# A change to a kernel

A Trainium2 kernel in raw Bass. Each change is traced through the code before it is run; then its result is given, and at the end why.

## The inputs

The reference program's inputs, by name, type and shape:

~~~text
L0_attn_X: float32 [2, 1024, 128]
L0_attn_Wq: float32 [8, 8]
L0_attn_Wk: float32 [8, 8]
L0_attn_Wv: float32 [8, 8]
L0_attn_Wo: float32 [128, 128]
L0_attn_bo: float32 [128]
L0_ffn_w_gate: float32 [128, 8]
L0_ffn_b_gate: float32 [8]
L0_ffn_W1: float32 [8, 128, 512]
L0_ffn_b1: float32 [8, 512]
L0_ffn_W2: float32 [8, 512, 128]
L0_ffn_b2: float32 [8, 128]
L1_attn_W_attn: float32 [128, 384]
L1_attn_b_attn: float32 [384]
L1_attn_W_proj: float32 [128, 128]
L1_attn_b_proj: float32 [128]
L1_attn_bias_table: float32 [32, 16]
L1_ffn_W_gate: float32 [128, 8]
L1_ffn_b_gate: float32 [8]
L1_ffn_W1: float32 [8, 128, 128]
L1_ffn_b1: float32 [8, 128]
L1_ffn_W2: float32 [8, 128, 128]
L1_ffn_b2: float32 [8, 128]
L2_attn_Wq: float32 [128, 128]
L2_attn_bq: float32 [128]
L2_attn_Wk: float32 [128, 128]
L2_attn_bk: float32 [128]
L2_attn_Wv: float32 [128, 128]
L2_attn_bv: float32 [128]
L2_attn_Wo: float32 [128, 128]
L2_attn_bo: float32 [128]
L2_ffn_w_gate: float32 [352, 128]
L2_ffn_w_up: float32 [352, 128]
L2_ffn_w_down: float32 [128, 352]
L3_attn_ln_w: float32 [128]
L3_attn_ln_b: float32 [128]
L3_attn_Wh: float32 [128, 512]
L3_attn_bh: float32 [512]
L3_attn_Wqk: float32 [128, 128]
L3_attn_bqk: float32 [128]
L3_attn_qk_w: float32 [4, 128]
L3_attn_qk_b: float32 [4, 128]
L3_attn_rel_table: float32 [32]
L3_attn_Wout: float32 [256, 128]
L3_attn_bout: float32 [128]
L3_ffn_attn_mask: bool [512, 512]
L3_ffn_Wg: float32 [128, 16]
L3_ffn_Wq: float32 [16, 128, 64]
L3_ffn_bq: float32 [16, 64]
L3_ffn_Wkv: float32 [16, 128, 128]
L3_ffn_bkv: float32 [16, 128]
L3_ffn_Wo: float32 [16, 64, 128]
L3_ffn_bo: float32 [128]
L3_ffn_ln_g: float32 [128]
L3_ffn_ln_b: float32 [128]
~~~

## The kernel

This version passes the check below. Parts that the changes do not touch are left out, as marked.

~~~python
from contextlib import ExitStack
import numpy as np
import concourse.bass as bass
from concourse import mybir
F32 = mybir.dt.float32
BF16 = mybir.dt.bfloat16
I32 = mybir.dt.int32
ALU = mybir.AluOpType
ACT = mybir.ActivationFunctionType
AX = mybir.AxisListType
P = 128
BATCH = 2
SEQ = 1024
TOK = BATCH * SEQ
NT = TOK // P
# ... lines 16 to 31 left out
class Order:
    def __init__(self, nc, ctx, eng, name):
        self.eng, self.sem, self.n, self.base = eng, nc.alloc_semaphore(name), 0, None
    def done(self, ins):
        self.n += 1
        ins.then_inc(self.sem, 1)
    def settle(self):
        if self.base is None:
            self.eng.wait_ge(self.sem, self.n)
        else:
            self.eng.wait_ge(self.sem, self.base + self.n)
    def step(self, ins):
        self.done(ins)
        self.settle()
    def enter(self, index, per_turn):
        self.start, self.turn, self.base = self.n, per_turn, index * per_turn
    def leave(self, turns):
        assert self.n - self.start == self.turn, (self.n - self.start, self.turn)
        self.n, self.base = self.start + self.turn * turns, None
def rows_bcast(ap, parts):
    return ap.rearrange("(a n) -> a n", a=1).to_broadcast([parts, ap.shape[0]])
def column(ap):
    return ap.rearrange("(n a) -> n a", a=1)
def norm_phase(nc, S, name):
    with nc.cleanup_on_exit(), ExitStack() as ctx:
        sb = lambda n, s, d=F32: ctx.enter_context(nc.sbuf_tensor(f"{name}_{n}", s, d))
        sem = lambda n: nc.alloc_semaphore(f"{name}_{n}")
# ... lines 59 to 64 left out
        var_ready, std_ready, xn_ready, turned, copied = (
            sem(n) for n in ("var_ready", "std_ready", "xn_ready", "turned", "copied"))
        block = ctx.enter_context(nc.Block())
        @block.vector
        def _(dve):
            own = Order(nc, ctx, dve, f"{name}_dve")
# ... lines 71 to 78 left out
            own.step(nc.vector.reciprocal(rstd[:], std[:]))
            for t in range(NT):
                nc.vector.tensor_scalar(S.xn[:, t, :], S.x[:, t, :], mv[:, t, 0:1], rstd[:, t:t + 1],
                                        ALU.subtract, ALU.mult).then_inc(xn_ready, 1)
        @block.scalar
        def _(act):
            act.wait_ge(var_ready, 1)
            nc.scalar.activation(std[:], mv[:, :, 1], ACT.Sqrt, bias=eps[:]).then_inc(std_ready, 1)
            for g in range(NT // 4):
                act.wait_ge(turned, g + 1)
                nc.scalar.copy(S.xnT[:, g * 512:(g + 1) * 512],
                               tp[:, g].rearrange("p a b -> p (a b)")).then_inc(copied, 1)
            act.wait_ge(copied, NT // 4)
        @block.tensor
        def _(pe):
            for g in range(NT // 4):
                pe.wait_ge(xn_ready, 4 * g + 4)
                for t in range(4 * g, 4 * g + 4):
                    last = nc.tensor.transpose(tp[:, g, t % 4, :], S.xn[:, t, :], S.ident[:])
                last.then_inc(turned, 1)
def split_phase(nc, S, name, layer):
    with nc.cleanup_on_exit(), ExitStack() as ctx:
        sb = lambda n, s, d=F32: ctx.enter_context(nc.sbuf_tensor(f"{name}_{n}", s, d))
        sem = lambda n: nc.alloc_semaphore(f"{name}_{n}")
# ... lines 103 to 108 left out
        scores_in, evac, split, v_ready, v_done, v_filled = (
            sem(n) for n in ("proj", "evac", "split", "v_proj", "v_evac", "v_filled"))
        stored = [sem(f"stored{s}") for s in range(2)]
# ... lines 112 to 130 left out
        def _(act):
            own = Order(nc, ctx, act, f"{name}_act")
# ... lines 133 to 145 left out
        def _(dve):
            own = Order(nc, ctx, dve, f"{name}_dve")
            for i, (b, side) in enumerate(jobs):
                s = i % 2
                dve.wait_ge(evac, i + 1)
                if i >= 2:
                    dve.wait_ge(stored[s], 16 * NP_ * (i // 2))
                f, r = full[:, s, :], rest[:, s, :]
                own.step(nc.vector.tensor_copy(parts[:, s, 0, :], f))
                own.step(nc.vector.tensor_tensor(r, f, parts[:, s, 0, :], ALU.subtract))
                own.step(nc.vector.tensor_copy(parts[:, s, 1, :], r))
                nc.vector.tensor_tensor(parts[:, s, 2, :], r, parts[:, s, 1, :],
                                        ALU.subtract).then_inc(split, 1)
            dve.wait_ge(v_filled, 2)
            for t in range(NT):
                dve.wait_ge(v_ready, t + 1)
                dst = v[:, t // BT, :, t % BT, 0:HD]
                src = pv[:, t % 2, 0:P].rearrange("p (h d) -> p h d", h=HEADS)
                if layer == 0:
                    nc.vector.tensor_copy(dst, src).then_inc(v_done, 1)
                else:
                    nc.vector.tensor_tensor(dst, src, S.bv[:].rearrange("p (h d) -> p h d", h=HEADS),
                                            ALU.add).then_inc(v_done, 1)
        @block.gpsimd
        def _(pool):
            nc.gpsimd.memset(S.vo[:, 1:, :], 0.0).then_inc(v_filled, 1)
            pool.wait_ge(v_filled, 1)
            nc.gpsimd.memset(v[:, :, :, :, HD:HD + 1], 1.0).then_inc(v_filled, 1)
        @block.sync
        def _(sp):
            for i, (b, side) in enumerate(jobs):
                sp.wait_ge(split, i + 1)
                for n, pair in enumerate(PAIRS):
                    sp.dma_start(S.stack[b, :, n, side, :], parts[:, i % 2, pair[side], :]
# ... lines 180 to 186 stand in the diff
    LATE, TURN = uses.index("late"), uses.index("turn")
    LEAD = 8
    PAIR_END = [uses.index((pr, BT - 1, 1)) + 1 for pr in range(2)]
    groups = [(h, kt) for h in range(2) for kt in range(4 * h + 4 if causal else BT)]
    lows = [max(kt * P - 512 * h, 0) if causal else 0 for h, kt in groups]
    widths = np.array([512 - lo for lo in lows])
    share = [round(float(c)) for c in np.cumsum(widths) * USES / widths.sum()]
    share = [b - a for a, b in zip([0] + share, share)]
    G = len(groups)
    STEPS = QUAD * G
    NE = 3
    A_DMA, B_DMA = (96, 144) if causal else (64, 80)
    assert USES % 2 == 0 and G % 2 == 0 and sum(share) == USES
    with nc.cleanup_on_exit(), ExitStack() as ctx:
        sb = lambda n, s, d=F32: ctx.enter_context(nc.sbuf_tensor(f"{name}_{n}", s, d))
        sem = lambda n: nc.alloc_semaphore(f"{name}_{n}")
        slot_v = sb("slot_v", [P, 2, QUAD, BT, VW])
        if causal:
            bias_a = sb("bias_a", [P, QUAD, NEAR], BF16)
# ... lines 206 to 211 stand in the diff
        acc = ctx.enter_context(nc.psum_tensor(f"{name}_acc", [P, 512], F32))
        a_loaded = [sem(f"a_loaded{pr}") for pr in range(2)]
        b_loaded = [sem(f"b_loaded{buf}") for buf in range(2)]
        rows_loaded = [sem(f"rows_loaded{pr}") for pr in range(2)]
        zeroed, late_loaded, m_full, m_empty, part_ready, e_full, p_full, p_empty, acc_empty = (
            sem(n) for n in ("zeroed", "late_loaded", "m_full", "m_empty", "part_ready",
                             "e_full", "p_full", "p_empty", "acc_empty"))
        block = ctx.enter_context(nc.Block())
        a_src = S.stack_heads.rearrange("(q pr jj) r (s t) -> pr jj s q r t", pr=2, jj=2, s=2)
        b_src = S.stack_heads.rearrange("(q pr jj) r (s t) -> jj s q r pr t", pr=2, jj=2, s=2)
        @block.sync
        def _(sp):
            def load_a(q, pr):
                for jj in range(2):
                    for s, dst in enumerate((S.a_still[64 * jj:64 * jj + ROWS, pr, jj, :],
                                             S.a_moving[64 * jj:64 * jj + ROWS, pr, :])):
                        sp.dma_start(dst, a_src[pr, jj, s][bass.ds(q, 1)].rearrange("o r t -> (o r) t")
                                     ).then_inc(a_loaded[pr], 16)
                    if causal:
                        sp.dma_start(bias_a[:, 2 * pr + jj, :], S.hankel(q * QUAD + (2 * pr + jj), 0)
                                     ).then_inc(a_loaded[pr], 16)
            def load_b(q, buf):
                for jj in range(2):
                    for s, dst in enumerate((S.b_moving[64 * jj:64 * jj + ROWS, buf],
                                             S.b_still[64 * jj:64 * jj + ROWS, buf, :, jj, :])):
                        sp.dma_start(dst, b_src[jj, s][bass.ds(q, 1)].rearrange("o r pr t -> (o r) pr t")
                                     ).then_inc(b_loaded[buf], 16)
                sp.dma_start(slot_v[:, buf].rearrange("p j t c -> p (j t c)"),
                             S.vo[:, bass.ds(q + 1, 1), :].rearrange("p o c -> p (o c)")).then_inc(b_loaded[buf], 16)
                if causal:
                    for j in range(QUAD):
                        sp.dma_start(bias_b[:, buf, j], S.hankel(q * QUAD + j, None)).then_inc(b_loaded[buf], 16)
            def load_rows(pr, buf):
# ... lines 245 to 276 left out
        def _(pool):
            for dst, src in loads:
                pool.dma_start(dst, src).then_inc(late_loaded, 16)
            if loads:
                pool.wait_ge(late_loaded, 16 * len(loads))
        @block.tensor
        def _(pe):
# ... lines 284 to 286 left out
            def a_use(q, use):
# ... lines 288 to 295 left out
                width = (qt + 1) * P if causal else SEQ
                for h in range(2):
# ... lines 298 to 300 left out
                    near = [kt for kt in (qt - 1, qt) if causal and 4 * h <= kt < 4 * h + 4]
# ... lines 302 to 308 left out
            def scores(q, g, j, buf):
# ... lines 310 to 315 left out
                step = q * STEPS + s
                pe.wait_ge(p_full, step + (NE if s == 0 and (STEPS - 1) % NE == 0 else 1))
                lo = lows[g]
                near = [qt for qt in (kt, kt + 1) if causal and 4 * h <= qt < 4 * h + 4]
# ... lines 320 to 322 left out
                if near:
                    a, b = (near[0] - kt) * P, (near[-1] + 1 - kt) * P
                    at = near[0] * P - 512 * h
                    for part in range(PARTS):
                        last = nc.tensor.matmul(ebank[:, s % NE, at:at + b - a], S.anti[:],
                                                bias_b[:, buf, j, part, a:b], start=False, stop=part == PARTS - 1)
# ... lines 329 to 392 left out
                        nc.scalar.activation(probs[:, g % 2, j, lows[g]:512], ebank[:, s % NE, lows[g]:512],
                                             ACT.Exp).then_inc(p_full, 1)
                copy_out(u, 1)
        @block.vector
        def _(dve):
            dve.sem_inc(m_empty, 2)
            nc.vector.memset(negmax[:], 0.0).then_inc(zeroed, 1)
            dve.wait_ge(zeroed, 1)
            def split(index, number, loads, bank, pr):
                dve.wait_ge(m_full, index)
                if loads is not None:
                    dve.wait_ge(rows_loaded[pr], loads)
                src = mbank[0:2 * BT, bank, 0:P]
                nc.vector.tensor_copy(mparts[:, pr, 0, :], src).then_inc(part_ready, 1)
                dve.wait_ge(part_ready, number)
                nc.vector.tensor_tensor(mparts[:, pr, 1, :], src, mparts[:, pr, 0, :],
                                        ALU.subtract).then_inc(m_empty, 1)
            def quad(q, loaded, earlier):
                for use, what in enumerate(uses):
                    index = q * USES + (use + 1)
                    if what == "late":
                        split(index, q * 2 + 1, q * 64 - 64 if earlier else None, use % 2, 1)
                    elif what == "turn":
                        split(index, q * 2 + 2, q * 64 if loaded else None, use % 2, 0)
                    else:
                        pr, qt, jj = what
                        dve.wait_ge(m_full, index)
                        at = jj * BT + qt
                        nc.vector.tensor_reduce(negmax[:, pr, at:at + 1],
                                                mbank[:, use % 2, 0:(qt + 1) * P if causal else SEQ],
                                                AX.X, ALU.max, negate=True).then_inc(m_empty, 1)
            quad(0, False, False)
            quad(1, True, False)
# ... lines 426 to 431 stand in the diff
        sb = lambda n, s, d=F32: ctx.enter_context(nc.sbuf_tensor(f"{name}_{n}", s, d))
        sem = lambda n: nc.alloc_semaphore(f"{name}_{n}")
        y = sb("y", [P, 2, P])
        yT = sb("yT", [P, 2, P])
        rden = sb("rden", [P, 2, HEADS])
        den = sb("den", [P, 2, HEADS])
        xb = sb("xb", [P, NT, P])
        op = ctx.enter_context(nc.psum_tensor(f"{name}_op", [P, 2, 512], F32))
        tp = ctx.enter_context(nc.psum_tensor(f"{name}_tp", [P, 2, 512], F32))
        pr = ctx.enter_context(nc.psum_tensor(f"{name}_pr", [P, 2, 512], F32))
        o_turned, r_ready, y_ready, y_turned, copied, product, added, biased, den_ready = (
            sem(n) for n in ("o_turned", "r_ready", "y_ready", "y_turned", "copied", "product", "added", "biased",
                             "den_ready"))
        block = ctx.enter_context(nc.Block())
        @block.tensor
        def _(pe):
            for i in range(NT + 2):
                if i < NT:
                    if i >= 2:
                        pe.wait_ge(y_ready, i - 1)
                    if linear:
                        last = nc.tensor.matmul(op[:, i % 2, 0:P + HEADS], linear[0][:, i * P:(i + 1) * P],
                                                linear[1][:, i // BT, :], start=True, stop=True)
                    for q in range(0 if linear else BQ):
                        last = nc.tensor.transpose(
                            op[:, i % 2, q * P:(q + 1) * P],
                            S.vo[:, i // BT * BQ + q, i % BT * P:(i % BT + 1) * P], S.ident[:])
                    last.then_inc(o_turned, 1)
                t = i - 1
                if 0 <= t < NT:
                    pe.wait_ge(y_ready, t + 1)
                    if t >= 2:
                        pe.wait_ge(copied, t - 1)
                    nc.tensor.transpose(tp[:, t % 2, 0:P], y[:, t % 2, :], S.ident[:]).then_inc(y_turned, 1)
                t = i - 2
                if t >= 0:
                    pe.wait_ge(copied, t + 1)
                    if t >= 2:
                        pe.wait_ge(added, t - 1)
# ... lines 471 to 473 left out
        def _(dve):
            nc.vector.tensor_tensor(xb[:], S.x[:], bias.unsqueeze(1).to_broadcast([P, NT, P]),
                                    ALU.add).then_inc(biased, 1)
            dve.wait_ge(biased, 1)
            for i in range(NT + 2):
# ... lines 479 to 497 left out
                if t >= 0:
                    dve.wait_ge(product, t + 1)
                    nc.vector.tensor_tensor(S.x[:, t, :], pr[:, t % 2, 0:P], xb[:, t, :],
                                            ALU.add).then_inc(added, 1)
        @block.scalar
        def _(act):
            for t in range(NT):
# ... lines 505 to 507 left out
                nc.scalar.copy(yT[:, t % 2, :], tp[:, t % 2, 0:P]).then_inc(copied, 1)
            act.wait_ge(copied, NT)
def moe_phase(nc, S, name, top, w_gate, gate_bias, w1, b1, w2, b2):
    MC = w2.shape[2]
    CH = 512
    HB = 4
    E = EXPERTS
    with nc.cleanup_on_exit(), ExitStack() as ctx:
        sb = lambda n, s, d=F32: ctx.enter_context(nc.sbuf_tensor(f"{name}_{n}", s, d))
        sem = lambda n: nc.alloc_semaphore(f"{name}_{n}")
# ... lines 518 to 529 left out
        wb_loaded = [sem(f"wb_loaded{i}") for i in range(4)]
        gated, shifted, exped, w_ready, w_turned, wT_ready, w_stored, wE_loaded, b2_full, h_full, h_done, y_full, y_empty, summed, summed_start, turned, added = (
            sem(n) for n in ("gated", "shifted", "exped", "w_ready", "w_turned", "wT_ready", "w_stored",
                             "wE_loaded", "b2_full", "h_full", "h_done", "y_full", "y_empty", "summed",
                             "summed_start", "turned", "added"))
        block = ctx.enter_context(nc.Block())
        @block.tensor
        def _(pe):
# ... lines 538 to 568 left out
            for t in range(NT):
                if t >= HB:
                    pe.wait_ge(added, t - HB + 1)
                nc.tensor.matmul(hp[:, t % HB, 0:P], wE[:, t * P:(t + 1) * P], b2, start=True, stop=False)
                nc.tensor.matmul(hp[:, t % HB, 0:P], total[:, t * P:(t + 1) * P], S.ident[:],
                                 start=False, stop=True).then_inc(turned, 1)
# ... lines 575 to 608 left out
        def _(dve):
            own = Order(nc, ctx, dve, f"{name}_dve")
            logit3 = logit[:]
            def row_max(i, src):
                own.step(nc.vector.tensor_reduce(mx[:, i, :], src[:], AX.X, ALU.max))
                return mx[:, i, :].unsqueeze(2).to_broadcast([P, NT, E])
            def best(i, src, out):
                m = row_max(i, src)
                own.step(nc.vector.tensor_tensor(tie[:], src[:], m, ALU.is_ge))
                own.step(nc.vector.tensor_tensor(tie[:], tie[:], S.falling[:].unsqueeze(1).to_broadcast([P, NT, E]),
                                                 ALU.mult))
                m = row_max(i + 1, tie)
                own.step(nc.vector.tensor_tensor(out[:], tie[:], m, ALU.is_equal))
            dve.wait_ge(gated, 1)
            own.step(nc.vector.tensor_tensor(logit3, gp[:, 0:NT * E].rearrange("p (t e) -> p t e", e=E),
                                             gate_bias.unsqueeze(1).to_broadcast([P, NT, E]), ALU.add))
            if top == 1:
# ... lines 626 to 629 left out
                own.step(nc.vector.tensor_reduce(mx[:, 3, :], expo[:], AX.X, ALU.add))
                own.step(nc.vector.reciprocal(mx[:, 4, :], mx[:, 3, :]))
                own.step(nc.vector.tensor_tensor(left[:], expo[:],
                                                 mx[:, 4, :].unsqueeze(2).to_broadcast([P, NT, E]), ALU.mult))
                nc.vector.tensor_tensor(w[:], left[:], pick[:], ALU.mult).then_inc(w_ready, 1)
            else:
                best(0, logit, pick)
                own.step(nc.vector.scalar_tensor_tensor(left[:], pick[:], -3e38, logit3, ALU.mult, ALU.add))
                best(2, left, pick2)
                own.step(nc.vector.tensor_tensor(pick[:], pick[:], pick2[:], ALU.add))
# ... lines 640 to 645 left out
            with dve.Fori(0, TOK // CH) as c:
                for e in range(E):
# ... lines 648 to 654 left out
                    part = total[:, bass.ds(c * CH, CH)]
                    nc.vector.tensor_tensor(part, part, prod[:, e % 2, :], ALU.add).then_inc(summed, 1)
            for t in range(NT):
                dve.wait_ge(turned, t + 1)
                nc.vector.tensor_tensor(S.x[:, t, :], hp[:, t % HB, 0:P], S.x[:, t, :], ALU.add).then_inc(added, 1)
def linear_phase(nc, S, name, qT, state):
    with nc.cleanup_on_exit(), ExitStack() as ctx:
        sb = lambda n, s, d=F32: ctx.enter_context(nc.sbuf_tensor(f"{name}_{n}", s, d))
        sem = lambda n: nc.alloc_semaphore(f"{name}_{n}")
# ... lines 664 to 671 left out
        proj, z_ready, low_ready, exp_ready, act_ready, v_proj, v_ready, kv_ready = (
            sem(n) for n in ("proj", "z_ready", "low_ready", "exp_ready", "act_ready", "v_proj", "v_ready",
                             "kv_ready"))
        G = NT // 4
# ... lines 676 to 714 left out
        def _(dve):
            own = Order(nc, ctx, dve, f"{name}_dve")
            nc.vector.memset(v[:, :, P:P + 1], 1.0).then_inc(v_ready, 1)
            def front(i):
# ... lines 719 to 722 left out
                if i < G:
                    nc.vector.tensor_scalar(z[:, i % 2, :], ps[:, i % 2, :], S.b2col[:, 0:1], None,
                                            ALU.add).then_inc(z_ready, 1)
                else:
                    nc.vector.tensor_tensor(z[:, i % 2, :].rearrange("p (t c) -> p t c", c=P),
                                            ps[:, i % 2, :].rearrange("p (t c) -> p t c", c=P),
                                            S.b_row[:, 3, :].unsqueeze(1).to_broadcast([P, 4, P]),
                                            ALU.add).then_inc(z_ready, 1)
                dve.wait_ge(z_ready, i + 1)
                nc.vector.tensor_scalar(low[:, i % 2, :], z[:, i % 2, :], 0.0, None, ALU.min).then_inc(low_ready, 1)
            def back(i):
# ... lines 734 to 737 left out
                nc.vector.scalar_tensor_tensor(dst, z[:, i % 2, :], 0.0, expo[:, i % 2, :], ALU.max,
                                               ALU.add).then_inc(act_ready, 1)
            for i in range(2 * G):
                front(i)
                if i:
                    back(i - 1)
            back(2 * G - 1)
            for g in range(G):
                dve.wait_ge(v_proj, g + 1)
                nc.vector.tensor_tensor(v[:, 4 * g:4 * g + 4, 0:P],
                                        pv[:, g % 2, :].rearrange("p (t c) -> p t c", c=P),
                                        S.b_row[:, 4, :].unsqueeze(1).to_broadcast([P, 4, P]),
                                        ALU.add).then_inc(v_ready, 1)
            for b in range(BATCH):
                dve.wait_ge(kv_ready, b + 1)
                own.done(nc.vector.tensor_tensor(state[:, b, 0:P], kv[:, b, 0:P], S.same_head[:], ALU.mult))
                own.done(nc.vector.tensor_tensor(state[:, b, P:P + HEADS], S.head_of[:],
                                                 kv[:, b, P:P + 1].to_broadcast([P, HEADS]), ALU.mult))
            own.settle()
FP4 = 16
def fp4_steps(nc, own, src, out, blocks, tmp):
    V = nc.vector
    n = blocks * FP4
    wide = lambda a: a.rearrange("p (b k) -> p b k", k=FP4)
    spread = lambda a: a.unsqueeze(2).to_broadcast([P, blocks, FP4])
    u, magic = tmp["u"][:, 0:n], tmp["magic"][:, 0:n]
    inv, big = tmp["inv"][:, 0:blocks], tmp["big"][:, 0:blocks]
    own.step(V.tensor_reduce(big, wide(src), AX.X, ALU.max, apply_absolute_value=True))
    own.step(V.tensor_scalar(big, big, 1.0 / 6.0, 1e-12, ALU.mult, ALU.max))
    own.step(V.reciprocal(inv, big))
    own.step(V.tensor_scalar(inv, inv, 1.0 - 2.0 ** -22, None, ALU.mult))
    own.step(V.tensor_tensor(wide(u), wide(src), spread(inv), ALU.mult))
    own.step(V.tensor_scalar(magic.bitcast(I32), u.bitcast(I32), 0x7F800000, None, ALU.bitwise_and))
    own.step(V.tensor_scalar(magic, magic, 1.0, 1.5 * 2.0 ** 22, ALU.max, ALU.mult))
    own.step(V.tensor_tensor(u, u, magic, ALU.add))
    own.step(V.tensor_tensor(u, u, magic, ALU.subtract))
    return V.tensor_tensor(wide(out), wide(u), spread(big), ALU.mult)
# ... lines 775 to 787 stand in the diff
        xqT = sb("xqT", [P, TOK])
        sil = sb("sil", [P, 2, F])
        h = sb("h", [P, 2, G * F])
        hq = sb("hq", [P, 2, G * F])
        hT = sb("hT", [P, 2, 3, P])
        tmp = {n: sb(n, [P, NT * P]) for n in ("u", "magic")}
        tmp.update({n: sb(n, [P, NT * P // FP4]) for n in ("inv", "big")})
# ... lines 795 to 807 stand in the diff
                                               S.ident[:])
                last.then_inc(turned, 1)
            pe.wait_ge(copied, 1)
# ... lines 811 to 818 stand in the diff
                                               xq[:, (4 * i + t) * P:(4 * i + t + 1) * P], S.ident[:])
                last.then_inc(turned, 1)
            pe.wait_ge(copied, 3 + NT // 4)
            for i in range(NT + 2 * G):
                if i < NT:
                    if i >= 2:
                        pe.wait_ge(h_ready, i - 1)
                    for side in range(2):
                        last = nc.tensor.matmul(ps[:, i % 2, side, 0:F], xqT[:, i * P:(i + 1) * P],
                                                wgu[:, side, 0:F], start=True, stop=True)
                    last.then_inc(gu, 1)
                t = i - 2 * G
                if t >= 0:
                    pe.wait_ge(hq_ready, t // G + 1)
                    if t >= 2:
                        pe.wait_ge(h_copied, t - 1)
                    for j, (at, w) in enumerate(FC):
                        o = (t % G) * F + at
                        last = nc.tensor.transpose(tp[0:w, t % 2, j * P:(j + 1) * P],
                                                   hq[:, t // G % 2, o:o + w], S.ident[:])
                    last.then_inc(h_turned, 1)
                    pe.wait_ge(h_copied, t + 1)
                    if t >= 2:
                        pe.wait_ge(added, t - 1)
                    for j, (at, w) in enumerate(FC):
                        last = nc.tensor.matmul(po[:, t % 2, 0:P], hT[0:w, t % 2, j, :], wd[0:w, j, :],
                                                start=j == 0, stop=j == 2)
                    last.then_inc(down, 1)
        @block.scalar
        def _(act):
            for i in range(2):
                act.wait_ge(turned, i + 1)
                nc.scalar.copy(wgu[:, i, :], tp[:, i, 0:3 * P]).then_inc(copied, 1)
            act.wait_ge(turned, 3)
            nc.scalar.copy(wd[0:FC[2][1], :, :].rearrange("p j c -> p (j c)"), tp[0:FC[2][1], 0, 0:3 * P])
            nc.scalar.copy(wd[FC[2][1]:P, 0:2, :].rearrange("p j c -> p (j c)"),
                           tp[FC[2][1]:P, 0, 0:2 * P]).then_inc(copied, 1)
            for i in range(NT // 4):
                act.wait_ge(turned, 4 + i)
                nc.scalar.copy(xqT[:, i * 512:(i + 1) * 512], tp[:, (i + 1) % 2, :]).then_inc(copied, 1)
            for i in range(NT + 2 * G):
                if i < NT:
                    act.wait_ge(gu, i + 1)
                    if i >= 2:
                        act.wait_ge(h_ready, i - 1)
                    nc.scalar.activation(sil[:, i % 2, :], ps[:, i % 2, 0, 0:F], ACT.Silu).then_inc(siluted, 1)
                t = i - 2 * G
                if t >= 0:
                    act.wait_ge(h_turned, t + 1)
                    if t >= 2:
                        act.wait_ge(down, t - 1)
                    nc.scalar.copy(hT[0:FC[2][1], t % 2, :, :].rearrange("p j c -> p (j c)"),
                                   tp[0:FC[2][1], t % 2, 0:3 * P])
                    nc.scalar.copy(hT[FC[2][1]:P, t % 2, 0:2, :].rearrange("p j c -> p (j c)"),
                                   tp[FC[2][1]:P, t % 2, 0:2 * P]).then_inc(h_copied, 1)
            act.wait_ge(h_copied, NT)
# ... lines 875 to 884 stand in the diff
            for g in range(NG):
                for t in range(G * g, G * g + G):
                    dve.wait_ge(siluted, t + 1)
                    if g >= 2:
# ... lines 889 to 903 stand in the diff
def renorm_phase(nc, S, name):
    with nc.cleanup_on_exit(), ExitStack() as ctx:
        sb = lambda n, s, d=F32: ctx.enter_context(nc.sbuf_tensor(f"{name}_{n}", s, d))
        sem = lambda n: nc.alloc_semaphore(f"{name}_{n}")
        stats = sb("stats", [P, NT, 6])
        mv = sb("mv", [P, NT, 2])
        std = sb("std", [P, NT])
        rstd = sb("rstd", [P, NT])
        eps = sb("eps", [P, 1])
        z = sb("z", [P, NT, P])
        zw = sb("zw", [P, NT, P])
        zg = sb("zg", [P, NT, P])
        tp = ctx.enter_context(nc.psum_tensor(f"{name}_tp", [P, 4, 4, P], F32))
        var_ready, std_ready, z_ready, zw_ready, side, turned, copied = (
            sem(n) for n in ("var_ready", "std_ready", "z_ready", "zw_ready", "side", "turned", "copied"))
        block = ctx.enter_context(nc.Block())
        row = lambda i: S.row3[:, i, :].unsqueeze(1).to_broadcast([P, 4, P])
        @block.vector
        def _(dve):
            own = Order(nc, ctx, dve, f"{name}_dve")
            own.done(nc.vector.memset(eps[:], LN_EPS))
            for t in range(NT):
                own.done(nc.vector.bn_stats(stats[:, t, :], S.xn[:, t, :]))
            own.settle()
            for t in range(NT):
                last = nc.vector.bn_aggr(mv[:, t, :], stats[:, t, :])
            last.then_inc(var_ready, 1)
            dve.wait_ge(std_ready, 1)
            own.step(nc.vector.reciprocal(rstd[:], std[:]))
            for t in range(NT):
                nc.vector.tensor_scalar(z[:, t, :], S.xn[:, t, :], mv[:, t, 0:1], rstd[:, t:t + 1],
                                        ALU.subtract, ALU.mult).then_inc(z_ready, 1)
            for g in range(NT // 4):
                s = slice(4 * g, 4 * g + 4)
                dve.wait_ge(z_ready, 4 * g + 4)
                own.step(nc.vector.tensor_tensor(zw[:, s], z[:, s], row(0), ALU.mult))
                nc.vector.tensor_tensor(zw[:, s], zw[:, s], row(1), ALU.add).then_inc(zw_ready, 1)
            for g in range(NT // 4):
                s = slice(4 * g, 4 * g + 4)
                dve.wait_ge(side, 3 * g + 3)
                own.step(nc.vector.tensor_tensor(S.x[:, s], S.x[:, s], S.xn[:, s], ALU.add))
                own.step(nc.vector.tensor_tensor(S.x[:, s], S.x[:, s], zg[:, s], ALU.add))
        @block.gpsimd
        def _(pool):
            for g in range(NT // 4):
                s = slice(4 * g, 4 * g + 4)
                pool.wait_ge(z_ready, 4 * g + 4)
                for i, op in ((2, ALU.mult), (3, ALU.add), (4, ALU.add)):
# ... lines 952 to 955 left out
        def _(act):
            act.wait_ge(var_ready, 1)
            nc.scalar.activation(std[:], mv[:, :, 1], ACT.Sqrt, bias=eps[:]).then_inc(std_ready, 1)
            for g in range(NT // 4):
                act.wait_ge(turned, g + 1)
                nc.scalar.copy(S.xnT[:, g * 512:(g + 1) * 512],
                               tp[:, g].rearrange("p a b -> p (a b)")).then_inc(copied, 1)
            act.wait_ge(copied, NT // 4)
        @block.tensor
        def _(pe):
            for g in range(NT // 4):
# ... lines 967 to 969 left out
                last.then_inc(turned, 1)
def gau_phase(nc, S, name):
    with nc.cleanup_on_exit(), ExitStack() as ctx:
        sb = lambda n, s, d=F32: ctx.enter_context(nc.sbuf_tensor(f"{name}_{n}", s, d))
        sem = lambda n: nc.alloc_semaphore(f"{name}_{n}")
# ... lines 975 to 994 left out
        (row_full, row_ready, row_stored, rev_loaded, rev_full, bias_ready, h_full, pre_ready, hv_ready, qk_full, qk_ready,
         aff_ready, kt_full, kt_ready, a_full, parts_ready, a_ready, st_full, st_ready, o_full, gated_ready, g_full,
         gT_ready, p_full, added) = (
            sem(n) for n in ("row_full", "row_ready", "row_stored", "rev_loaded", "rev_full", "bias_ready", "h_full",
                             "pre_ready", "hv_ready", "qk_full", "qk_ready", "aff_ready", "kt_full", "kt_ready",
                             "a_full", "parts_ready", "a_ready", "st_full", "st_ready", "o_full", "gated_ready",
                             "g_full", "gT_ready", "p_full", "added"))
        G = NT // 4
# ... lines 1003 to 1011 left out
        def _(pe):
# ... lines 1013 to 1063 left out
            def project(t):
                pe.wait_ge(gated_ready, t + 1)
                if t >= 2:
                    pe.wait_ge(gT_ready, t - 1)
                    pe.wait_ge(added, t - 1)
# ... lines 1069 to 1113 left out
        def _(dve):
            own = Order(nc, ctx, dve, f"{name}_dve")
            dve.wait_ge(row_full, 1)
            nc.vector.tensor_copy(row[:], po[0:1, 0:2 * P]).then_inc(row_ready, 1)
            for g in range(G):
                dve.wait_ge(qk_ready, g + 1)
                for dst, i in affine:
                    nc.vector.tensor_scalar(dst[:, g * 512:(g + 1) * 512], qk[:, g % 2, :], S.aff3[:, i:i + 1],
                                            S.aff3[:, 4 + i:5 + i], ALU.mult, ALU.add).then_inc(aff_ready, 1)
            for t in range(NT):
# ... lines 1124 to 1126 left out
                nc.vector.tensor_tensor(pre[:, t % 2, :], ps[:, t % 2, :], S.bh3[:], ALU.add).then_inc(pre_ready, 1)
            dve.wait_ge(rev_full, 1)
            own.step(nc.vector.tensor_tensor(biasT[:], po[:, 0:P], S.quad_mask[:, 0, :], ALU.mult))
            nc.vector.tensor_tensor(biasT[:], biasT[:], S.quad_mask[:, 1, :], ALU.add).then_inc(bias_ready, 1)
            dve.wait_ge(bias_ready, 1)
            def weights(t):
                s = t % 2
                dve.wait_ge(a_full, t + 1)
                own.done(nc.vector.tensor_tensor(sim[:, s, :], pa[:, s, 0:P], biasT[:], ALU.add))
                own.step(nc.vector.tensor_tensor(lin[:, s, :], pa[:, s, P:2 * P], S.lin_mask[:], ALU.mult))
                own.step(nc.vector.scalar_tensor_tensor(sq[:, s, :], sim[:, s, :], 0.0, sim[:, s, :], ALU.max,
# ... lines 1138 to 1140 left out
                nc.vector.tensor_tensor(amat[:, s, :], sq[:, s, :], lin[:, s, :], ALU.add).then_inc(a_ready, 1)
            def add(t):
                dve.wait_ge(p_full, t + 1)
                nc.vector.tensor_tensor(S.x[:, t, :], pg[:, t % 2, HIDDEN:HIDDEN + P], S.x[:, t, :],
                                        ALU.add).then_inc(added, 1)
            weights(0)
            for t in range(NT + 1):
                if t + 1 < NT:
                    weights(t + 1)
# ... lines 1150 to 1155 left out
                if t:
                    add(t - 1)
# ... lines 1158 to 1184 left out
def setup_phase(nc, S, I):
    with nc.cleanup_on_exit(), ExitStack() as ctx:
        sb = lambda n, s, d=F32: ctx.enter_context(nc.sbuf_tensor(f"setup_{n}", s, d))
        sem = lambda n: nc.alloc_semaphore(f"setup_{n}")
# ... lines 1189 to 1200 left out
        consts, first, blocks, blocked, rest, zeroed, ones_set, ones_loaded, turned, copied, stored, rel_ready = (
            sem(n) for n in ("consts", "first", "blocks", "blocked", "rest", "zeroed", "ones_set",
                             "ones_loaded", "turned", "copied", "stored", "rel"))
# ... lines 1204 to 1216 left out
        late = [
# ... lines 1218 to 1251 left out
            (S.wfp[:, 6 * P:6 * P + 352], I["L2_ffn_w_down"]),
        ]
        for i, n in enumerate(("L2_ffn_w_gate", "L2_ffn_w_up")):
            late += [(S.wfp[:, (3 * i + j) * P:(3 * i + j + 1) * P], I[n][j * P:(j + 1) * P]) for j in range(2)]
            late.append((S.wfp[0:352 - 2 * P, (3 * i + 2) * P:(3 * i + 3) * P], I[n][2 * P:352]))
        S.late = late
        @block.sync
        def _(sp):
# ... lines 1260 to 1264 left out
            for i, n in enumerate(small_names):
                sp.dma_start(tall[:, i, :], bass.AP(I[n].tensor, I[n].offset, [[0, HEADS], [HD, HD], [1, HD]])
                             ).then_inc(blocks, 16)
# ... lines 1268 to 1270 left out
            sp.wait_ge(blocks, 48)
# ... lines 1272 to 1293 left out
        def _(dve):
            nc.vector.memset(S.b_still[:], 0.0).then_inc(zeroed, 1)
            for i in range(2):
                nc.vector.memset(S.wfp[352 - 2 * P:P, (3 * i + 2) * P:(3 * i + 3) * P], 0.0)
# ... lines 1298 to 1301 left out
            dve.wait_ge(blocks, 48)
# ... lines 1303 to 1309 left out
            dve.wait_ge(turned, 1)
# ... lines 1311 to 1319 left out
            dve.wait_ge(turned, 2)
            nc.vector.tensor_copy(S.wt0[:], ps[:, 1:4, 0:P])
            nc.vector.tensor_copy(S.wot[:], ps[:, 4:8, 0:P]).then_inc(copied, 1)
            dve.wait_ge(turned, 3)
# ... lines 1324 to 1329 left out
            nc.vector.tensor_copy(S.wot4[:], ps[:, 0, 0:P]).then_inc(copied, 1)
            dve.wait_ge(copied, 2)
        @block.tensor
        def _(pe):
            pe.wait_ge(consts, 64)
            pe.wait_ge(rel_ready, 1)
            nc.tensor.matmul(ps[0:HEADS, 0, 0:W], rel[:], table[:], start=True, stop=True).then_inc(turned, 1)
# ... lines 1337 to 1342 left out
            last.then_inc(turned, 1)
# ... lines 1344 to 1346 left out
            nc.tensor.transpose(ps[:, 0, P:P + 5 * EXPERTS], b1[:], S.ident[0:5 * EXPERTS, 0:5 * EXPERTS]
                                ).then_inc(turned, 1)
def network(nc, I, out, layers=(0, 1, 2, 3)):
    with ExitStack() as ctx:
        sb = lambda n, s, d=F32: ctx.enter_context(nc.sbuf_tensor(n, s, d))
        S = Store()
        S.x = sb("x", [P, NT, P])
        S.xn = sb("xn", [P, NT, P])
        S.xnT = sb("xnT", [P, TOK])
        S.ident = sb("ident", [P, P])
        S.anti32 = sb("anti32", [P, P])
        S.anti = sb("anti", [P, P], BF16)
        S.b_row = sb("b_row", [P, 6, P])
        S.b2col = sb("b2col", [P, 1])
        S.same_head = sb("same_head", [P, P])
        S.head_of = sb("head_of", [P, HEADS])
        S.wfp = sb("wfp", [P, 6 * P + 352])
        S.bqk_raw = sb("bqk_raw", [P, 2])
        S.bqk = sb("bqk", [P, 2])
        S.wt0 = sb("wt0", [P, 3, P])
        S.wot = sb("wot", [P, 4, P])
        S.wot4 = sb("wot4", [P, P])
        S.gate_w = sb("gate_w", [P, 2, EXPERTS])
        S.gate_b = sb("gate_b", [P, 2, EXPERTS])
        S.falling = sb("falling", [P, EXPERTS])
        S.b1 = sb("b1", [P, 5 * EXPERTS])
        S.b2_0 = sb("b2_0", [EXPERTS, P])
        S.b2_1 = sb("b2_1", [EXPERTS, P])
        S.w_dram = nc.dram_tensor("w_rows", (EXPERTS, TOK), F32).ap()
        S.quad_mask = sb("quad_mask", [P, 2, P])
        S.lin_mask = sb("lin_mask", [P, P])
        S.table3 = sb("table3", [BUCKETS, 2 * P])
        S.rel3 = sb("rel3", [BUCKETS, 1])
        S.wh3 = sb("wh3", [P, 4 * P])
        S.wqk3 = sb("wqk3", [P, P])
        S.wo3 = sb("wo3", [P, 2, P])
        S.bh3 = sb("bh3", [P, 4 * P])
        S.col3 = sb("col3", [P, 1])
        S.row3 = sb("row3", [P, 5, P])
        S.aff3 = sb("aff3", [P, 8])
        S.row3_dram = nc.dram_tensor("row3_dram", (1, 2 * P), F32).ap()
        S.bv = S.b_row[:, 2, :]
        stack = nc.dram_tensor("stack", (BATCH, P, NP_, 2, SEQ), BF16)
        S.trow = nc.dram_tensor("trow", (BATCH * HEADS, PARTS, P + NEAR), BF16)
        S.stack = stack.ap()
        S.stack_heads = S.stack.rearrange("b (h d) n s t -> (b h) (d n) (s t)", h=HEADS)
        def hankel(n, part):
            at = S.trow.ap()[bass.ds(n, 1)].offset
            W = P + NEAR
            if part is None:
                return bass.AP(S.trow, at, [[1, P], [W, PARTS], [1, NEAR]])
            return bass.AP(S.trow, at, [[1, P], [1, NEAR]])
        S.hankel = hankel
        first_half = ctx.enter_context(ExitStack())
        early = lambda n, s, d=F32: first_half.enter_context(nc.sbuf_tensor(n, s, d))
        S.vo = early("vo", [P, NQUAD + 1, SEQ])
        S.a_still = early("a_still", [P, 2, 2, SEQ], BF16)
        S.a_moving = early("a_moving", [P, 2, SEQ], BF16)
        S.b_still = early("b_still", [P, 2, 2, 2, SEQ], BF16)
        S.b_moving = early("b_moving", [P, 2, 2, SEQ], BF16)
        S.wa1 = early("wa1", [P, 3 * P])
        S.wp1 = early("wp1", [P, P])
        S.w1_0 = early("w1_0", [P, EXPERTS, 4 * P])
        S.w2_0 = early("w2_0", [P, EXPERTS, 4, P])
        S.w1_1 = early("w1_1", [P, EXPERTS, P])
        S.w2_1 = early("w2_1", [P, EXPERTS, 1, P])
        S.wqk = [[S.wt0[:, 0, :], S.wt0[:, 1, :]], [S.wa1[:, 0:P], S.wa1[:, P:2 * P]]]
        S.wv = [S.wt0[:, 2, :], S.wa1[:, 2 * P:3 * P]]
        setup_phase(nc, S, I)
        if 0 in layers:
            norm_phase(nc, S, "n0")
            split_phase(nc, S, "s0", 0)
            attention_phase(nc, S, "a0", False, S.late)
            project_phase(nc, S, "p0", S.wot[:, 0, :], S.b_row[:, 0, :])
            moe_phase(nc, S, "m0", 1, S.gate_w[:, 0, :], S.gate_b[:, 0, :], S.w1_0, S.b1[:, 0:4 * EXPERTS],
                      S.w2_0, S.b2_0[:])
# ... lines 1423 to 1429 stand in the diff
        first_half.close()
        if 2 in layers:
            norm_phase(nc, S, "n2")
            with nc.sbuf_tensor("q2T", [P, TOK], F32) as qT, nc.sbuf_tensor("state", [P, BATCH, P + HEADS], F32) as st:
                linear_phase(nc, S, "l2", qT, st)
                project_phase(nc, S, "p2", S.wot4[:], S.b_row[:, 5, :], linear=(qT, st))
            fp4_phase(nc, S, "f2")
        if 3 in layers:
            norm_phase(nc, S, "n3")
            renorm_phase(nc, S, "r3")
            gau_phase(nc, S, "g3")
        with nc.semaphore("written") as written, nc.Block() as block:
            @block.sync
            def _(sp):
                sp.dma_start(out.rearrange("b (t p) c -> p (b t) c", p=P), S.x[:]).then_inc(written, 16)
                sp.wait_ge(written, 16)
LAYERS = (0, 1, 2, 3)
def kernel(**inputs):
    import concourse.bacc as bacc
    from concourse.bass_utils import run_bass_kernel_spmd
    nc = bacc.Bacc("TRN2", target_bir_lowering=False, num_devices=1)
    arrays, args = {}, {}
    given = dict(inputs)
    given.pop("L3_ffn_attn_mask")
    given["ident"] = np.eye(P, dtype=np.float32)
    given["anti"] = np.ascontiguousarray(np.eye(P, dtype=np.float32)[::-1])
    given["buckets"] = buckets()
    given["buckets3"] = buckets3()
    given["quad_mask"], given["lin_mask"] = group_masks()
    given["head_of"] = np.ascontiguousarray(np.repeat(np.eye(HEADS, dtype=np.float32), HD, axis=0))
    given["same_head"] = np.ascontiguousarray(np.kron(np.eye(HEADS), np.ones((HD, HD))).astype(np.float32))
    for name, value in given.items():
        a = np.ascontiguousarray(value)
        arrays[f"in_{name}"] = a
        args[name] = nc.dram_tensor(f"in_{name}", a.shape, mybir.dt.from_np(a.dtype), kind="ExternalInput").ap()
# ... lines 1465 to 1468 left out
~~~

## The check

Each version is built for the chip and then run in the instruction-level simulator with its race detector on. The run must end, and the outputs must be finite and agree with the reference within bounds. A version can fail by a data race, a semaphore race, a deadlock, NaN or inf, wrong values, a read of memory that it has not written, or a refusal by the build. The simulator fills memory that was never written with NaN and refuses most reads of bytes that still belong to an earlier tile.

## Change 1, to the kernel above

~~~diff
--- before.py
+++ after.py
@@ -180,7 +180,7 @@
                                  ).then_inc(stored[i % 2], 16)
             for s in range(2):
                 sp.wait_ge(stored[s], 16 * NP_ * (len(jobs) // 2))
-def attention_phase(nc, S, name, causal, loads=()):
+def attention_phase(nc, S, name, causal, loads=(), weights=None):
     units = [(pr, qt, jj) for pr in range(2) for qt in range(BT) for jj in range(2)]
     uses = units[:2] + ["late"] + units[2:18] + ["turn"] + units[18:]
     USES = len(uses)
@@ -206,6 +206,10 @@
             bias_b = sb("bias_b", [P, 2, QUAD, PARTS, NEAR], BF16)
         probs = sb("probs", [P, 2, QUAD, 512])
         negmax = sb("negmax", [P, 2, 2 * BT])
+        if weights is not None:
+            blocks = weights.shape[1] // FP4 // 2
+            fp4_tmp = {n: sb(n, [P, blocks * FP4]) for n in ("u", "magic")}
+            fp4_tmp.update({n: sb(n, [P, blocks]) for n in ("inv", "big")})
         mparts = sb("mparts", [2 * BT, 2, 2, P], BF16)
         mbank = ctx.enter_context(nc.psum_tensor(f"{name}_mbank", [P, 2, SEQ], F32))
         ebank = ctx.enter_context(nc.psum_tensor(f"{name}_ebank", [P, NE, 512], F32))
@@ -426,6 +430,11 @@
             with dve.Fori(2, NQUAD) as u:
                 quad(u, True, True)
             split(NQUAD * USES + 1, NQUAD * 2 + 1, NQUAD * 64 - 64, 0, 1)
+            if weights is not None:
+                own = Order(nc, ctx, dve, f"{name}_dve")
+                for i in range(2):
+                    part = weights[:, i * blocks * FP4:(i + 1) * blocks * FP4]
+                    own.step(fp4_steps(nc, own, part, part, blocks, fp4_tmp))
 def project_phase(nc, S, name, w, bias, linear=None):
     BQ = HEADS // QUAD
     with nc.cleanup_on_exit(), ExitStack() as ctx:
@@ -775,13 +784,13 @@
 def fp4_phase(nc, S, name):
     F = 352
     FC = [(0, P), (P, P), (2 * P, F - 2 * P)]
-    WB = (6 * P + F) // FP4
-    G = 2
+    XC = 2
+    G = 4
     NG = NT // G
     with nc.cleanup_on_exit(), ExitStack() as ctx:
         sb = lambda n, s, d=F32: ctx.enter_context(nc.sbuf_tensor(f"{name}_{n}", s, d))
         sem = lambda n: nc.alloc_semaphore(f"{name}_{n}")
-        wq = sb("wq", [P, 6 * P + F])
+        wq = S.wfp
         wgu = sb("wgu", [P, 2, 3 * P])
         wd = sb("wd", [P, 3, P])
         xq = sb("xq", [P, NT * P])
@@ -795,13 +804,12 @@
         ps = ctx.enter_context(nc.psum_tensor(f"{name}_ps", [P, 2, 2, 512], F32))
         tp = ctx.enter_context(nc.psum_tensor(f"{name}_tp", [P, 2, 512], F32))
         po = ctx.enter_context(nc.psum_tensor(f"{name}_po", [P, 2, 512], F32))
-        wq_ready, x_ready, turned, copied, gu, siluted, h_ready, hq_ready, h_turned, h_copied, down, added = (
-            sem(n) for n in ("wq_ready", "x_ready", "turned", "copied", "gate_up", "silu", "h_ready",
+        x_ready, turned, copied, gu, siluted, h_ready, hq_ready, h_turned, h_copied, down, added = (
+            sem(n) for n in ("x_ready", "turned", "copied", "gate_up", "silu", "h_ready",
                              "hq_ready", "h_turned", "h_copied", "down", "added"))
         block = ctx.enter_context(nc.Block())
         @block.tensor
         def _(pe):
-            pe.wait_ge(wq_ready, 1)
             for i in range(2):
                 for j in range(3):
                     last = nc.tensor.transpose(tp[:, i, j * P:(j + 1) * P], wq[:, (3 * i + j) * P:(3 * i + j + 1) * P],
@@ -811,8 +819,8 @@
             for j, (at, w) in enumerate(FC):
                 last = nc.tensor.transpose(tp[0:w, 0, j * P:(j + 1) * P], wq[:, 6 * P + at:6 * P + at + w], S.ident[:])
             last.then_inc(turned, 1)
-            pe.wait_ge(x_ready, 1)
             for i in range(NT // 4):
+                pe.wait_ge(x_ready, i * XC // (NT // 4) + 1)
                 pe.wait_ge(copied, i + 2)
                 for t in range(4):
                     last = nc.tensor.transpose(tp[:, (i + 1) % 2, t * P:(t + 1) * P],
@@ -875,10 +883,11 @@
         @block.vector
         def _(dve):
             own = Order(nc, ctx, dve, f"{name}_dve")
-            fp4_steps(nc, own, S.wfp[:], wq[:], WB, tmp).then_inc(wq_ready, 1)
-            dve.wait_ge(wq_ready, 1)
-            fp4_steps(nc, own, S.xn[:].rearrange("p t c -> p (t c)"), xq[:], NT * P // FP4, tmp).then_inc(x_ready, 1)
-            dve.wait_ge(x_ready, 1)
+            n = NT * P // XC
+            for c in range(XC):
+                fp4_steps(nc, own, S.xn[:].rearrange("p t c -> p (t c)")[:, c * n:(c + 1) * n],
+                          xq[:, c * n:(c + 1) * n], n // FP4, tmp).then_inc(x_ready, 1)
+                dve.wait_ge(x_ready, c + 1)
             def add(t):
                 dve.wait_ge(down, t + 1)
                 nc.vector.tensor_tensor(S.x[:, t, :], po[:, t % 2, 0:P], S.x[:, t, :], ALU.add).then_inc(added, 1)
@@ -889,15 +898,14 @@
                         dve.wait_ge(hq_ready, g - 1)
                     nc.vector.tensor_tensor(h[:, g % 2, (t % G) * F:(t % G + 1) * F], sil[:, t % 2, :],
                                             ps[:, t % 2, 1, 0:F], ALU.mult).then_inc(h_ready, 1)
+                    if t > 2 * G:
+                        add(t - 2 * G - 1)
                 dve.wait_ge(h_ready, G * (g + 1))
                 if g >= 2:
                     dve.wait_ge(h_turned, G * (g - 1))
                 fp4_steps(nc, own, h[:, g % 2, :], hq[:, g % 2, :], G * F // FP4, tmp).then_inc(hq_ready, 1)
                 dve.wait_ge(hq_ready, g + 1)
-                if g >= 2:
-                    for t in range(G * (g - 2), G * (g - 1)):
-                        add(t)
-            for t in range(G * (NG - 2), NT):
+            for t in range(NT - 2 * G - 1, NT):
                 add(t)
 GROUP = 32
 HIDDEN = 2 * P
@@ -1423,7 +1431,7 @@
         if 1 in layers:
             norm_phase(nc, S, "n1")
             split_phase(nc, S, "s1", 1)
-            attention_phase(nc, S, "a1", True)
+            attention_phase(nc, S, "a1", True, weights=S.wfp[:])
             project_phase(nc, S, "p1", S.wp1[:], S.b_row[:, 1, :])
             moe_phase(nc, S, "m1", 2, S.gate_w[:, 1, :], S.gate_b[:, 1, :], S.w1_1,
                       S.b1[:, 4 * EXPERTS:5 * EXPERTS], S.w2_1, S.b2_1[:])
~~~

### Trace

1. The diff, in order.
- `attention_phase` gains `weights=None`.
- With `weights` given it allocates SBUF tensors `u`, `magic`, `inv`, `big`.
- After the last `split` on the Vector queue it makes an `Order` and runs two in-place `fp4_steps` over halves of the weights.
- `fp4_phase` gets `XC = 2` and `G` from 2 to 4, so `NG` is 4. `wq` becomes `S.wfp`, and `wq_ready` goes: its increment, its PE wait and the Vector queue's own wait.
- The PE wait on `x_ready` moves inside the four-trip transpose loop.
- The Vector queue quantizes `S.xn` in two chunks, incrementing `x_ready` twice.
- The `add` calls move from group ends into the tile loop, with a new tail range.
- Layer 1 passes `weights=S.wfp[:]`.

2. Shapes of the new weight work. `S.wfp` has 6*128+352 = 1120 columns. `blocks = 1120 // 16 // 2` = 35, so each half has 560 columns: `[0:560]` and `[560:1120]`. Does the cut split a block of 16? 560/16 = 35 exactly, so all 70 blocks keep their old boundaries and values. `u` and `magic` hold 560 each, `inv` and `big` 35 each, exactly what `fp4_steps` slices.

3. In-place use: `src` and `out` are the same AP. Is the source read after it is overwritten? `fp4_steps` reads `src` in the reduce and in `wide(u) = wide(src) * spread(inv)`, and both are `own.step`, which waits for completion. The returned op reads only `u` and `big` and writes `out`. In place is sound. The caller wraps it in `own.step`, so the second half, which rewrites `big` and `u`, starts after the first has finished. Each call makes nine steps plus the returned one, giving totals of 10 and 20. `base` is None, so waits are on `self.n`. The code sits after the `Fori`, so nothing is repeated per trip.

4. Who writes `S.wfp` first? The setup `late` list holds its DMAs, and the memsets fill rows 96 to 127 of the two short blocks. Attention a0 receives `S.late`, and the Pool queue waits `late_loaded, 16 * len(loads)` before that block ends. Attention a1 is a later block. The padding zeros give `big` = 1e-12 and a quotient of 0, so they remain finite. The loop writes in attention a1 once, and `LAYERS` contains 1 and 2, so quantization happens exactly once before use.

5. Vector neighbours in attention. The preceding `split` writes `mparts` and increments `m_empty`; the new ops touch neither. `own` has its own semaphore, and only this queue increments it. No local printed name clashes: `split` is the Vector-local function, and `part`, `blocks` and `own` are new there. All operands are fp32 in SBUF, or I32 views of fp32 with the same bitwise form already used by `fp4_phase`. Nothing else printed in a1 accesses `wfp`.

6. Space. Attention grows by 2240+2240+140+140 = 4760 bytes per partition. HEADS, EXPERTS, PARTS and NEAR are in left-out lines. With the plausible 16 heads (NQUAD 8), 8 experts, 3 parts and NEAR 256, persistent tensors come to about 50200 bytes, the first-half tensors 116736, and a1's own tensors 8192+2048+12288+16384+64+1024 = 40000. The sum is near 206940, or 211700 with the growth, against the about 208 KiB that the Trainium skill's SBUF page gives as usable. That fits by about 1 KiB, and smaller constants leave more. It remains a risk because the constants are not printed.

7. The space of `fp4_phase`. `h` and `hq` grow by 5632 bytes each and the 4480-byte `wq` goes: +6784. The first-half tensors are closed, and `qT` and `state` too, so there is ample room. The largest slice of `tmp` is now `G*F` = 1408 of 2048, with 88 blocks of 128. PSUM is unchanged: `ps` 4 banks, `tp` 2, `po` 2.

8. The removed `wq_ready` wait. Could PE transpose weights before they are quantized? The writes end in a1's block, settled by `own.step`, and several blocks lie between. PE only reads `S.wfp`, and nothing in this phase writes it. The question closes on the end of a1's block.

9. `x_ready`. `i * XC // 4 + 1` gives 1, 1, 2, 2 for i = 0..3. Trips 0 and 1 read `xq` columns 0 to 1023 and trips 2 and 3 read 1024 to 2047; chunk c writes `c*1024` onward. Vector waits `x_ready, c + 1`, so reuse of `big` and `u` follows chunk completion. `copied, i + 2` still guards `tp[:, (i+1)%2]`, and `turned` keeps its order.

10. Hand run of the main loop, start. Vector groups 0 and 1 process tiles 0 to 7 with no adds, needing gate/up pairs 1 to 8. PE issues those at i = 0..7 with no lagged work, waiting only on `h_ready, i - 1`. At i = 8, t = 0: gate/up 9 after `h_ready` 7, then `hq_ready` 1, transposes, `h_copied` 1, down 1. ACT reaches the copy after silu 9, which needs `gu` 9 and `h_ready` 7. All are available.

11. The middle, where a cycle is likeliest. PE at i = 10 (t = 2) waits `added` 1. `add(0)` follows Vector tile 9, which needs `gu` 10 from i = 9, and `add(0)` needs down 1 from i = 8. At i = 11, `added` 2 comes from `add(1)` after tile 10, fed by i = 10. Vector tile 11 then does `add(2)`, needing down 3 from i = 10. Group 2 quantization waits `h_turned` 4: t = 3 is transposed at i = 11, before that trip's `added` wait. At i = 13, `added` 4 is `add(3)` after tile 12, whose `gu` 13 was issued at i = 12; i = 12 needed `added` 3, already met before the group 2 quantization. No cycle forms.

12. The end. Tile 15 needs `gu` 16 from i = 15, then `add(6)` needs down 7 from i = 14, which needed `added` 5 from tile 13. Group 3 quantization waits `h_turned` 8, met by t = 7 at i = 15. PE i = 16 needs `hq_ready` 3 and `added` 7, both met. Adds in the loop cover 0..6 (tiles 9..15) and the tail `range(16 - 8 - 1, 16)` covers 7..15: each once, in order. PE i = 20 reads group 3 after `hq_ready` 4.

13. Buffer hazards with G = 4. `h[:, g%2]` is rewritten after `hq_ready, g - 1`, so group g-2 has been consumed. `hq[:, g%2]` waits `h_turned, 4(g-1)`, exactly the transposes of groups up to g-2. PE indexes `hq[:, t // G % 2]` at offset `(t % G) * F`, matching the writes. `po[:, t%2]` is rewritten after `added, t - 1`, and each add waits `down, t + 1`. Adds touch distinct `S.x` tiles and none of the scratch.

14. Weighing. No race, shortage of increments, missed tile or unwritten read follows from the printed lines. The riskiest new access is PE's unguarded read of `S.wfp`, closed by the end of a1's earlier block. The interleaved adds are closed by steps 11 and 12. The remaining doubt is a1's SBUF total. The forecast is that the version passes.

Verdict before the run: it passes the check (chance of passing: 86 in 100).

### Result

The version passed the check.

## Why change 1 passed

A near version deadlocked:

~~~text
DeadlockException: Deadlock detected!
simulate(): machine quiescent with 25 timeline(s) still parked — deadlock:
  Core 0: PE waits for DVE, DVE waits for ACT, ACT waits for PE.
  The program has branches, so an instruction said to be still to come may never run.
  Core 0: PE is stuck at I-9369 (Matmult, kernel.py:852): f2_added (Sem110) is 0 and must be >= 1. DVE I-9778 (TensorTensor, kernel.py:893) would add 1, but comes 14 instructions after I-9753, where DVE is stuck; 15 more instructions would add to it.
[cut]
~~~

From that version to this one:

~~~diff
--- before.py
+++ after.py
@@ -899,4 +899,6 @@
                     nc.vector.tensor_tensor(h[:, g % 2, (t % G) * F:(t % G + 1) * F], sil[:, t % 2, :],
                                             ps[:, t % 2, 1, 0:F], ALU.mult).then_inc(h_ready, 1)
+                    if t > 2 * G:
+                        add(t - 2 * G - 1)
                 dve.wait_ge(h_ready, G * (g + 1))
                 if g >= 2:
@@ -904,8 +906,5 @@
                 fp4_steps(nc, own, h[:, g % 2, :], hq[:, g % 2, :], G * F // FP4, tmp).then_inc(hq_ready, 1)
                 dve.wait_ge(hq_ready, g + 1)
-                if g >= 2:
-                    for t in range(G * (g - 2), G * (g - 1)):
-                        add(t)
-            for t in range(G * (NG - 2), NT):
+            for t in range(NT - 2 * G - 1, NT):
                 add(t)
 GROUP = 32
~~~

The riskiest place is the PE wait `pe.wait_ge(added, t - 1)`, because `G = 4` makes PE lag by `2 * G` = 8 tiles. At i = 10, t = 2, PE first issues gate/up 11, then needs `added` 1 before the down matmul. So `add(0)` may depend on nothing that PE issues at i = 11 or later.

In this version, `if t > 2 * G:` places `add(0)` after Vector tile 9. That tile needs `gu` 10 from i = 9, and the add needs `down` 1 from i = 8. Each later add in the loop, up to `add(6)`, keeps the same distance: `add(k)` follows tile k + 9, while PE demands it at i = k + 10. The tail adds, from `add(7)` on, follow the group 3 quantization, which needs nothing from PE later than i = 15, while `add(7)` is first demanded at i = 17.

The near version ran `add(0)` only after group 2 was quantized, so after tile 11. Tile 11 needs `siluted` 12, hence `gu` 12 from i = 11, which PE cannot reach. This matches the message: PE stuck with `f2_added` 0 and 1 required, DVE waiting for ACT, ACT waiting for PE. The message does not name the semaphore on which DVE waits; `siluted` is the likely one.

With `G = 2` the old placement worked: `add(0)` followed tile 5, fed by i = 5, and was first demanded at i = 6. The deciding rule comes from the code: an add must not need a PE iteration later than the one waiting for it.

On a chip. No chip run of this version is shown, and a pass in the simulator leaves that open.

The trace in hindsight. The forecast was right. Step 11 decided it, showing that `add(0)` after tile 9 needs only PE work from i = 9 and i = 8; step 12 carried the check to the tail.

Step 6 has one false entry: its "8192+2048+12288+16384+64+1024 = 40000" gives `negmax` 64 bytes. `[P, 2, 2 * BT]` in F32, with `BT` 8, takes 128, so the sum is 40064 on its own assumptions. That step also rested on guessed values for left-out constants. The accepted build settles that the tensors fit, though not the margin estimated.

To carry over. When a software pipeline's group size also sets its lag, recompute for the first lagged trip which iteration feeds each release, and check that it precedes the iteration waiting for that release.
